# A change to a kernel

A Trainium2 kernel in raw Bass. Each change is traced through the code before it is run; then its result is given, and at the end why.

## The inputs

From the reference program:

~~~python
kernel_name = 'mk_gnn_resnorm_d1_gnn_r8_8cd8c2'
_drawn_inputs = setup_inputs
def setup_inputs(seed: int=0):
    np.random.seed(seed)
    _w = jnp.asarray
    def _rec_inputs():
        import jax
        import jax.numpy as jnp
        _gk = jax.random.key(seed)
        x = -0.000202 + 1 * jax.random.normal(jax.random.fold_in(_gk, 1), (6250, 128), jnp.float32)
        _s = jax.random.randint(jax.random.fold_in(_gk, 2), (100000,), 0, 6250, jnp.int32)
        _d = jax.random.randint(jax.random.fold_in(_gk, 3), (100000,), 0, 6250, jnp.int32)
        _loop = jnp.arange(6250, dtype=jnp.int32)
        src = jnp.concatenate([_s, _d, _loop])
        dst = jnp.concatenate([_d, _s, _loop])
        _o = jnp.argsort(dst, stable=True)
        src = src[_o]
        dst = dst[_o]
        edge_attr_128 = -6.47781e-05 + 0.999943 * jax.random.normal(jax.random.fold_in(_gk, 11), (206250, 128), jnp.float32)
        return (x, src, dst, edge_attr_128)
    x, src, dst, edge_attr_128 = _rec_inputs()
    def _L0_gnn_setup():
        import jax, jax.numpy as jnp
        import numpy as np
        N_NODES = 6250
        N_EDGES = 200000
        F = 128
        UNITS = 128
        def leaky_relu2(x):
            return jnp.where(x > 0, x, 0.2 * x)
        def glorot(key, shape):
            lim = np.sqrt(6.0 / (shape[0] + shape[1]))
            return jax.random.uniform(key, shape, jnp.float32, -lim, lim)
        key = jax.random.key(seed)
        ks = jax.random.split(key, 8)
        node = jax.random.normal(ks[0], (N_NODES, F), jnp.float32)
        edge = jax.random.normal(ks[1], (N_EDGES, F), jnp.float32)
        edge_index = jax.random.randint(ks[2], (N_EDGES, 2), 0, N_NODES, jnp.int64)
        W_lin = glorot(ks[3], (F, UNITS))
        b_lin = jnp.zeros((UNITS,), jnp.float32)
        W_att = glorot(ks[4], (2 * F, UNITS))
        b_att = jnp.zeros((UNITS,), jnp.float32)
        w_alpha = glorot(ks[5], (UNITS, 1))
        return {'node': node, 'edge': edge, 'edge_index': edge_index, 'W_lin': W_lin, 'b_lin': b_lin, 'W_att': W_att, 'b_att': b_att, 'w_alpha': w_alpha}
    _L0_gnn_all = _L0_gnn_setup()
    _L0_gnn_in = {k: v for k, v in _L0_gnn_all.items() if k in ('W_lin', 'b_lin', 'W_att', 'b_att', 'w_alpha')}
    del _L0_gnn_all
    return {'x': x, 'src': src, 'dst': dst, 'edge_attr_128': edge_attr_128, 'L0_gnn_W_lin': _L0_gnn_in['W_lin'], 'L0_gnn_b_lin': _L0_gnn_in['b_lin'], 'L0_gnn_W_att': _L0_gnn_in['W_att'], 'L0_gnn_b_att': _L0_gnn_in['b_att'], 'L0_gnn_w_alpha': _L0_gnn_in['w_alpha']}
def setup_inputs(seed=0):
    import zlib
    import numpy as np
    out = dict(_drawn_inputs(seed))
    spreads = {'L0_gnn_b_lin': (0.0, 0.1), 'L0_gnn_b_att': (0.0, 0.8)}
    factors = {}
    for name, (base, spread) in spreads.items():
        noise = np.random.default_rng([zlib.crc32(name.encode()), seed]).standard_normal(out[name].shape)
        drawn = base * np.exp(spread * noise) if base else spread * noise
        out[name] = jnp.asarray(drawn.astype(out[name].dtype))
    for name, factor in factors.items():
        out[name] = (out[name] * factor).astype(out[name].dtype)
    return out
~~~

## The kernel

This version passes the check below. Parts that the changes do not touch are left out, as marked.

~~~python
from contextlib import ExitStack
import concourse.bass as bass
from concourse import mybir
F32 = mybir.dt.float32
BF16 = mybir.dt.bfloat16
I32 = mybir.dt.int32
U8 = mybir.dt.uint8
ALU = mybir.AluOpType
ACT = mybir.ActivationFunctionType
AX_X = mybir.AxisListType.X
P = 128
BIG = float(2.0 ** 100)
# ... lines 13 to 15 left out
def gnn_kernel(nc, x, src, dst, w_lin, b_lin, w_att, b_att, w_alpha, out):
    N, F = x.shape
# ... lines 18 to 20 left out
    C = 4
    CHUNK = C * P
    PER = 4
    UNIT = P
    U = 8
    R = 2 * F
    PLACE = R + 1
# ... lines 28 to 31 left out
    UNIT_BITS = UNIT.bit_length() - 1
    PAD_PLACES = NB * (UNIT - 1)
    PROWS = -(-PAD_PLACES // W)
    PC = PROWS * W // P
    PAD_ROW = NB * P
# ... lines 37 to 40 left out
    SETS = OPEN + 1
    WINDOWS = W * P // UNIT
    HALVES = 2
    LEFT = HALVES * (NB - 1)
    KEPT = WINDOWS - LEFT
    NO = KEPT // PER
    LEFT_ROWS = LEFT * UNIT // W
    FULL_ROWS = P - LEFT_ROWS
    FROM = [0] + [W * P + n * FULL_ROWS * W for n in range(OPEN)]
    E_L = E - FROM[OPEN]
    ROWS_L, REST_L = E_L // W, E_L % W
    LEFT_AT = [None] + [FULL_ROWS] * (OPEN - 1) + [ROWS_L + 1]
    PADS_FROM = LEFT_AT[OPEN] + LEFT_ROWS
    NL = -(-((E_L + LEFT * UNIT + PAD_PLACES) // UNIT) // PER)
    NCHS = [NO] * OPEN + [NL]
    BEGIN = [NO * s for s in range(SETS)]
    NCH = sum(NCHS)
    EACH_LEFT = LEFT * UNIT // P
    assert F == P and KEPT == NO * PER and LEFT * UNIT == LEFT_ROWS * W and NO <= P and NB <= 50
    assert 0 < REST_L and PADS_FROM % 2 == 1 and 64 < PADS_FROM < 96 and PADS_FROM + PROWS <= P
    assert PAD_ROW % P == 0 and PAD_ROW + P <= 1 << SENDER_BITS and W == CHUNK
    def phases_of(s):
        return PHASES if s == OPEN else PHASES - HALVES.bit_length() + 1
    def runs_of(s):
        return 2 * (phases_of(s) - LOCAL)
    def phase_of(run):
        return LOCAL + (run + 1) // 2
    def stages_of(s, run):
        stages = LOCAL if run % 2 == 0 else (run + 1) // 2
        if run == runs_of(s) - 1:
            stages += LOCAL - UNIT_BITS
        return stages
    starts_in, ends_in, now = [], [], 0
    for run in range(runs_of(OPEN)):
        starts_in.append(now)
        now = (now + (LOCAL * (LOCAL + 1) // 2 if run == 0 else stages_of(OPEN, run))) % 2
        ends_in.append(now)
        now = 1 - now
    PAD_AT = ends_in[0]
    SORTED = [(starts_in[runs_of(s) - 1] + stages_of(s, runs_of(s) - 1)) % 2 for s in range(SETS)]
    PREPARING = 3
    COUNTING = 11
    PADDING = 10
# ... lines 84 to 92 stand in the diff
        ends = []
        for run in range(runs_of(s)):
            step += -(-stages_of(s, run) // 2)
            ends.append(step - 1)
            step += GAP
        return ends
    run_ends = [None] + [run_ends_of(s) for s in range(1, SETS)]
    SORT_FROM, SORTED_AT = [None, 1], [None]
    for s in range(1, SETS):
        SORTED_AT.append(SORT_FROM[s] + run_ends[s][-1])
        SORT_FROM.append(SORTED_AT[s] + 14)
    turn_at = {SORT_FROM[s] + run_ends[s][run] + 1: (s, run) for s in range(1, SETS) for run in range(runs_of(s) - 1)}
    rows_at = {SORTED_AT[s] + 1: s for s in range(1, SETS)}
    windows_at = {SORTED_AT[s] + 2: s for s in range(1, OPEN)}
    order_at = {SORTED_AT[s] + 3: s for s in range(1, OPEN)}
    places_at = {SORTED_AT[s] + 4 + n: (s, n) for s in range(1, OPEN) for n in (0, 1)}
    edges_at = {SORTED_AT[s] + 12: s + 1 for s in range(1, OPEN)}
    scatter_at = {SORTED_AT[s] + 14: s for s in range(1, OPEN)}
    read_at = {SORTED_AT[s] + 18: s for s in range(1, OPEN)}
    left_at = {SORT_FROM[s] + 6: s for s in range(1, SETS)}
    cols_at = {SORTED_AT[s] + 14: s for s in range(1, OPEN)}
    lanes_at = {SORTED_AT[s] + (13 if s < OPEN else 3): s for s in range(1, SETS)}
    store_at = {SORTED_AT[s] + (21 if s < OPEN else 11): s for s in range(1, SETS)}
    senders_at = {SORTED_AT[s] + (16 if s < OPEN else 4): s for s in range(1, SETS)}
    blocks_at = {at + 1: s for at, s in senders_at.items()}
    EMPTY_AT = SORTED_AT[OPEN - 1] + 3
    PADS_AT = SORT_FROM[OPEN] + PREPARING + COUNTING + LOCAL * (LOCAL - 1) // 4 + PADDING - 1
    TOTALS_AT = SORT_FROM[OPEN] + PREPARING + COUNTING + 1
    RAW_AT, LAST_AT, COUNT_AT = 12, 20, 23
    entry_at = {BEGIN[s] + 2: s for s in range(OPEN)}
    absent_at = {BEGIN[s] + 4: s for s in range(OPEN)}
    carry_at = {BEGIN[s] + 6: s for s in range(OPEN)}
    GROUPS = PER
    GROUP = KEPT // GROUPS
    boundary_at = {BEGIN[s + 1] - 3: s for s in range(OPEN)}
    group_at = {BEGIN[s] + NO // GROUPS * (g + 1) + 1: (s, g) for s in range(OPEN) for g in range(GROUPS - 1)}
    X_LESS_AT = 100
    single_no = {k: n for n, k in enumerate(range(ROW_CHUNKS - 1, NCH, ROW_CHUNKS))}
    single_of = {n: k for k, n in single_no.items()}
    units_by_pool = {k: [c for c in range(C) if c < C - 1 or k not in single_no] for k in range(NCH)}
    come = [0] * NCH
    for k in range(NCH):
        come[k] = (come[k - U] if k >= U else 0) + 16 * len(units_by_pool[k])
# ... lines 136 to 138 left out
    for name in (("rows", 0), ("order", 0), ("cols", 0)):
        aside_no[name] = len(aside_no) + 1
    for k in range(NCH):
        for kind, at in (("turn", turn_at), ("rows", rows_at), ("order", order_at), ("cols", cols_at),
# ... lines 143 to 150 left out
    PAIRS = -(-NB // 2)
# ... lines 152 to 154 left out
    table = nc.dram_tensor("qv_table", [(NB + 1) * P, R], F32, kind="Internal").ap()
    BYTES = R * 4
    table_bytes = table.bitcast(U8).rearrange("n r -> (n r)")
    pads_dram = nc.dram_tensor("pads", [P, PC], F32, kind="Internal").ap()
    sorted_dram = [nc.dram_tensor(f"windows{s}", [WINDOWS, UNIT], F32, kind="Internal").ap() for s in range(OPEN)]
    lanes_dram = [nc.dram_tensor(f"lane_list{s}", [P * W], BF16, kind="Internal").ap() for s in range(SETS)]
    with ExitStack() as ctx:
# ... lines 162 to 182 left out
        pad_rows = sb("pad_rows", [P, R], F32)
# ... lines 184 to 186 left out
        single_at = sb("single_at", [P, 2, UNIT], I32)
        single_rows = sb("single_rows", [P, RING_S, PLACE], F32)
# ... lines 189 to 252 left out
        rows = sb("rows", [P, U, C, PLACE], F32)
# ... lines 254 to 266 left out
        early = rows[:].rearrange("p u c r -> p (u c r)")
        qv_out = early[:, 0:4 * R].rearrange("p (s n r) -> p s n r", s=2, r=R)
        xT = early[:, 4 * R:4 * R + 8 * P].rearrange("p (s c) -> p s c", s=2)
# ... lines 270 to 342 left out
        p_ready = sem("p_ready")
        p_staged = sem("p_staged")
        qv_ready = sem("qv_ready")
        qv_stored = [sem("qv_stored0"), sem("qv_stored1")]
        ones_ready = sem("ones_ready")
        pad_rows_ready = sem("pad_rows_ready")
        pad_rows_stored = sem("pad_rows_stored")
        w_cols_ready = sem("w_cols_ready")
        single_found = sem("single_found")
        single_ready = sem("single_ready")
        fetched = [sem(f"fetched{n}") for n in range(COUNTS_S)]
        gathered = [sem(f"gathered{r}") for r in range(U)]
        onehotT_ready = sem("onehotT_ready")
        hidden_done = sem("hidden_done")
        sloped_ready = sem("sloped_ready")
        leaky_ready = sem("leaky_ready")
        masked_done = sem("masked_done")
        unit_low_ready = sem("unit_low_ready")
        new_low_ready = sem("new_low_ready")
        growth_ready = sem("growth_ready")
        weightsT_ready = sem("weightsT_ready")
        weights_done = sem("weights_done")
        weights_ready = sem("weights_ready")
        shrink_ready = sem("shrink_ready")
        low_sums_done = sem("low_sums_done")
        high_sums_done = sem("high_sums_done")
        sums_ready = sem("sums_ready")
        x_less = sem("x_less")
        finish = sem("finish")
        sqrt_done = sem("sqrt_done")
        divided = sem("divided")
        below = sem("below")
        exp_done = sem("exp_done")
        elu_ready = sem("elu_ready")
        summed = sem("summed")
        measured = sem("measured")
        spread = sem("spread")
        normed_a = sem("normed_a")
        normed_v = sem("normed_v")
        stored = sem("stored")
        SLICES = 7
        BY = NB // SLICES
        LEAD = 2
# ... lines 386 to 392 stand in the diff
            word = nc.values_load_multi_w_load_instructions(
                packed[:, k:k + 1],
                engines=(engine,), min_val=0, max_val=(1 << 30) - 1,
                skip_runtime_bounds_check_because="they are four numbers of blocks of eight bits, each below 64")[1][0]
            turn = times.bit_length() - 1
            return [nc.s_assert_within((word & 63) * times if turn > 8 * n else word >> 8 * n - turn & 63 * times,
                                       0, (NB - 1) * times,
                                       skip_runtime_bounds_check_because="they are numbers of blocks, below NB")
                    for n in range(PER)]
        def rows_at_unit(k, c):
            if c == C - 1 and k in single_no:
                return single_rows[:, single_no[k] % RING_S, :]
# ... lines 405 to 410 stand in the diff
        def y_ps(b, n=1):
            return y_places[b // BY % len(y_places)][:, b % BY * F:(b % BY + n) * F]
        block = ctx.enter_context(nc.Block())
        @block.sync
        def _(sp):
            def load_edges(s):
                whole = FULL_ROWS if 0 < s < OPEN else P if s == 0 else ROWS_L
                for side, a in enumerate((src, dst)):
                    sp.dma_start(keys_i[0:whole, side, :],
                                 a[FROM[s]:FROM[s] + whole * W].rearrange("(p c) -> p c", c=W)).then_inc(edges_in[s], 16)
                    if s == OPEN:
                        sp.dma_start(keys_i[ROWS_L:ROWS_L + 1, side, 0:REST_L],
                                     a[E - REST_L:E].rearrange("(p c) -> p c", p=1)).then_inc(edges_in[s], 16)
            load_edges(0)
            sp.wait_ge(filled, 2)
            sp.dma_start(x_sb[:, 0:NB - 1, :],
                         x[0:(NB - 1) * P, :].rearrange("(b p) f -> p b f", p=P)).then_inc(x_in, 16)
            sp.dma_start(x_sb[0:TAIL, NB - 1, :], x[(NB - 1) * P:N, :]).then_inc(x_in, 16)
            for g in range(PAIRS):
                n = min(2, NB - 2 * g)
                sp.wait_ge(qv_ready, g + 1)
                sp.dma_start(table[2 * g * P:(2 * g + n) * P, :].rearrange("(n p) r -> p n r", p=P),
                             qv_out[:, g % 2, 0:n, :]).then_inc(qv_stored[g % 2], 16)
            sp.wait_ge(pad_rows_ready, 3)
            sp.dma_start(table[PAD_ROW:PAD_ROW + P, :], pad_rows[:]).then_inc(pad_rows_stored, 16)
            def read_kept(s):
                sp.wait_ge(scattered, 64 * (s + 1))
                sp.dma_start(kept[0:NO, :], sorted_dram[s][0:KEPT, :].rearrange("(n c) e -> n (c e)", c=PER)).then_inc(kept_in[s], 16)
                sp.dma_start(firsts[0:GROUP, 0, :].bitcast(F32),
                             sorted_dram[s][0:KEPT, 0:1].rearrange("(g m) e -> m (g e)", m=GROUP), allow_slow_non_contiguous=True).then_inc(firsts_in[s], 16)
                following = sorted_dram[s][1:KEPT + 1, 0:1].rearrange("(g m) e -> m (g e)", m=GROUP)
                sp.dma_start(firsts[0:GROUP - 1, 1, :].bitcast(F32), following[0:GROUP - 1, :],
                             allow_slow_non_contiguous=True).then_inc(firsts_in[s], 16)
                sp.dma_start(firsts[GROUP - 1:GROUP, 1, 0:GROUPS - 1].bitcast(F32),
                             following[GROUP - 1:GROUP, 0:GROUPS - 1], allow_slow_non_contiguous=True).then_inc(firsts_in[s], 16)
            def store_lanes(s):
                sp.wait_ge(lanes_ready, s + 1)
                n = NCHS[s]
                sp.dma_start(lanes_dram[s][0:n * W].rearrange("(n w) -> n w", w=W), lane_rows[0:n, :]).then_inc(lanes_stored[s], 16)
            sp.wait_ge(cleared, 5)
            sp.wait_ge(aside_ps, aside_no["rows", 0])
            load_edges(1)
            read_kept(0)
            store_lanes(0)
            def lanes_of(k):
                s, n = place(k)
# ... lines 457 to 462 left out
                             ).then_inc(lanes_in[k % LANE_RING], 16)
            def besides(k):
                if k == RAW_AT:
                    sp.wait_ge(raw_ready, 1)
                    sp.dma_start(rows_i[0:ROWS_L, :], src[FROM[OPEN]:E - REST_L].rearrange("(p c) -> p c", c=W)).then_inc(raw_in, 16)
                    sp.dma_start(rows_i[ROWS_L:ROWS_L + 1, 0:REST_L],
                                 src[E - REST_L:E].rearrange("(p c) -> p c", p=1)).then_inc(raw_in, 16)
                if k in edges_at:
                    s = edges_at[k]
                    sp.wait_ge(aside_ps, aside_no["rows", s - 1])
                    if s == OPEN:
                        sp.wait_ge(emptied, 2)
                    load_edges(s)
                if k in read_at:
                    read_kept(read_at[k])
                if k in left_at:
                    s = left_at[k]
                    sp.wait_ge(prepared[s], 2)
                    sp.dma_start(keys[LEFT_AT[s]:LEFT_AT[s] + LEFT_ROWS, 0, :],
                                 sorted_dram[s - 1][KEPT:WINDOWS, :].rearrange("(n c) e -> n (c e)", c=PER)).then_inc(left_in, 16)
                    if s == OPEN:
                        sp.dma_start(left[:].bitcast(F32), sorted_dram[s - 1][KEPT:WINDOWS, :].rearrange("w e -> (w e)").rearrange(
                            "(p n) -> p n", n=EACH_LEFT)).then_inc(counts_in, 16)
                if k in store_at:
                    store_lanes(store_at[k])
                if k == PADS_AT + 6:
                    sp.wait_ge(pads_ready, 1)
                    sp.dma_start(pads_dram[:], pad_out[:]).then_inc(pads_stored, 16)
                if k == PADS_AT + 7:
                    sp.wait_ge(pads_stored, 16)
                    sp.dma_start(keys[PADS_FROM:PADS_FROM + PROWS, PAD_AT, :],
                                 pads_dram[:].rearrange("p c -> (p c)").rearrange("(q w) -> q w", w=W)).then_inc(pads_in, 16)
            starts = None
            def fetch_rows(k):
                nonlocal starts
                n = k // ROW_CHUNKS
                if n not in single_of:
                    return
                s, row = place(single_of[n])
                first, end = ROWS_TO[k % ROW_CHUNKS:k % ROW_CHUNKS + 2]
                if first == 0:
                    sp.wait_ge(single_ready, s + 1)
                    if n >= RING_S:
# ... lines 506 to 515 stand in the diff
            sp.wait_ge(qv_stored[0], 16 * (PAIRS - PAIRS // 2))
            sp.wait_ge(qv_stored[1], 16 * (PAIRS // 2))
            sp.wait_ge(pad_rows_stored, 16)
            for k in range(NCH):
                lanes_of(k)
                besides(k)
                fetch_rows(k)
            for first, end in BATCHES:
                last = min(end * BY, NB - LAST_V)
                sp.wait_ge(normed_a, last)
                sp.dma_start(out[first * BY * P:last * P, :].rearrange("(b p) f -> p b f", p=P),
                             x_sb[:, first * BY:last, :]).then_inc(stored, 16)
            sp.wait_ge(normed_v, LAST_V)
            sp.dma_start(out[(NB - LAST_V) * P:(NB - 1) * P, :].rearrange("(b p) f -> p b f", p=P),
                         x_sb[:, NB - LAST_V:NB - 1, :]).then_inc(stored, 16)
            sp.dma_start(out[(NB - 1) * P:N, :], x_sb[0:TAIL, NB - 1, :]).then_inc(stored, 16)
            sp.wait_ge(qv_stored[0], 16 * (PAIRS - PAIRS // 2))
            sp.wait_ge(qv_stored[1], 16 * (PAIRS // 2))
            sp.wait_ge(stored, 16 * (len(BATCHES) + 2))
        @block.gpsimd
        def _(pool):
            g = nc.gpsimd
            g.iota(block_i[:], pattern=[[1, NB + 1]], base=0, channel_multiplier=0).then_inc(consts, 1)
            g.iota(part_i[:], pattern=[[0, 1]], base=0, channel_multiplier=1).then_inc(consts, 1)
            g.iota(pad_i[:], pattern=[[1, PC]], base=0, channel_multiplier=PC).then_inc(consts, 1)
            g.iota(window_i[:], pattern=[[1, PER]], base=0, channel_multiplier=PER).then_inc(consts, 1)
            g.iota(places_i[:], pattern=[[1, KEPT]], base=0, channel_multiplier=0).then_inc(parts_made, 1)
            pool.wait_ge(filled, 4)
            for t, one in ((identf, 1.0), (other, 0.0)):
                g.affine_select(out=t[:], in_=t[:], compare_op=ALU.not_equal, fill=one, base=0,
                                pattern=[[-1, P]], channel_multiplier=1).then_inc(consts, 1)
            pool.wait_ge(weights_in, 11 * 16)
            low, high = slice(32, 64), slice(64, 96)
            g.tensor_copy(bias_parts[:], bias_f[:]).then_inc(bias_split, 1)
            pool.wait_ge(bias_split, 1)
            for at in (low, high):
                g.tensor_tensor(bias_f[at, :], bias_f[at, :], bias_parts[at, :], ALU.subtract).then_inc(bias_split, 1)
            pool.wait_ge(bias_split, 3)
            for at in (low, high):
                g.tensor_copy(bias_parts[at, :], bias_f[at, :]).then_inc(bias_split, 1)
            pool.wait_ge(bias_split, 5)
            g.tensor_tensor(bias_f[high, :], bias_f[high, :], bias_parts[high, :], ALU.subtract).then_inc(bias_split, 1)
            pool.wait_ge(bias_split, 6)
# ... lines 559 to 565 left out
            def scatter(s):
                pool.wait_ge(aside_out, aside_no["rows", s])
                pool.wait_ge(placed, s + 1)
                pool.nop(nofuse=True)
                for c in range(PER):
                    g.indirect_dma_start(
                        out=sorted_dram[s], out_offset=bass.IndirectOffsetOnAxis(ap=place_i[:, c:c + 1], axis=0),
                        in_=rows_of[:, c * UNIT:(c + 1) * UNIT], in_offset=None,
                    ).then_inc(scattered, 16)
            scatter(0)
            pool.wait_ge(qv_stored[0], 16 * (PAIRS - PAIRS // 2))
            pool.wait_ge(qv_stored[1], 16 * (PAIRS // 2))
            pool.wait_ge(pad_rows_stored, 16)
            def gather(k):
                s, n = place(k)
                if n == 0:
                    pool.wait_ge(unpacked, s + 1)
                if k >= U:
                    pool.wait_ge(high_sums_done, k - U + 1)
                pool.nop(nofuse=True)
                for c in units_by_pool[k]:
                    g.indirect_dma_start(
                        out=rows[:, k % U, c, 0:R], out_offset=None, in_=table,
                        in_offset=bass.IndirectOffsetOnAxis(ap=senders[:, s % 2, c * P + n:c * P + n + 1], axis=0),
# ... lines 590 to 595 left out
        def _(act):
# ... lines 597 to 612 left out
            def table_pair(g):
# ... lines 614 to 617 left out
                if g >= 2:
                    act.wait_ge(qv_stored[g % 2], g // 2 * 16)
# ... lines 620 to 646 left out
            def rows_out(s):
                if s:
                    act.wait_ge(scattered, 64 * min(s, OPEN))
                    aside_copy(("rows", s), rows_of[:], aside)
                else:
                    act.wait_ge(turned, 2 * (runs_of(0) - 1) + 1)
                    a.activation(rows_of[:], weights_ps, ACT.Copy).then_inc(aside_out, 1)
            def columns_out(s):
                aside_copy(("cols", s), columns[:].rearrange("p (c n) -> p c n", n=P)[:, :, 0:NO],
                           aside.rearrange("p (c n) -> p c n", n=P)[:, :, 0:NO])
            rows_out(0)
            for g in TABLE_LAST:
                table_pair(g)
            def stage_p(k):
                s, n = place(k)
                if n == 0:
                    act.wait_ge(blk_packed, 4 * (s + 1))
                of = blocks_of(mybir.EngineType.Activation, k, F)
                if k >= 2:
                    act.wait_ge(hidden_done, k - 1)
                for c in range(C):
                    last = a.activation(p_unit[:, k % 2, c * F:(c + 1) * F], p_all[:, bass.ds(of[c], F)], ACT.Copy)
                last.then_inc(p_staged, 1)
            def slope(k):
                act.wait_ge(hidden_done, k + 1)
                if k >= 2:
                    act.wait_ge(leaky_ready, k - 1)
                a.activation(sloped[:, k % 2, :], hidden_ps[:, k % 2, :], ACT.Copy, scale=SLOPE).then_inc(sloped_ready, 1)
            def weigh(k):
                if k >= 2:
                    act.wait_ge(weights_done, k - 1)
                act.wait_ge(new_low_ready, k + 1)
                at = place(k)[1] * 2 * PER + 2
                for n in range(PER):
                    unit = slice(n * UNIT, (n + 1) * UNIT)
                    last = a.activation(weightsT[:, k % 2, unit], masked_ps[:, k % 2, unit], ACT.Exp,
                                        bias=peaks[:, at + 2 * n:at + 2 * n + 1])
                last.then_inc(weightsT_ready, 1)
            def lessen(k):
                act.wait_ge(growth_ready, k + 1)
                if k >= 4:
                    act.wait_ge(sums_ready, (k - 3) * PER)
                a.activation(shrink[:, k % 4, :], growth[:, k % 4, :], ACT.Exp, scale=-1.0).then_inc(shrink_ready, 1)
            def copy_weights(k):
                act.wait_ge(weights_done, k + 1)
# ... lines 692 to 700 stand in the diff
                slope(k)
                stage_p(k + 2)
                if k >= 2:
                    lessen(k - 2)
            copy_weights(0)
            def step(k):
                if k + 2 < NCH:
                    weigh(k + 2)
                if k + 4 < NCH:
                    slope(k + 4)
                if k + 1 < NCH:
                    copy_weights(k + 1)
                if k + 2 < NCH:
# ... lines 714 to 719 stand in the diff
                    s, run = turn_at[k]
                    act.wait_ge(aside_ps, aside_no["turn", (s, run)])
                    piece_out(s, run, aside, keys[:, 1 - ends_in[run], :]).then_inc(aside_out, 1)
                if k in rows_at:
                    rows_out(rows_at[k])
                if k in cols_at:
                    columns_out(cols_at[k])
                if k == TOTALS_AT:
                    aside_copy(("totals", OPEN), sign_sums[:], aside[:, 0:NB + 1])
                if k in absent_at:
                    aside_copy(("absent", absent_at[k]), absent[:], aside[0:NB, 0:1], scale=-1.0, bias=1.0)
                if k in group_at:
                    group_out(*group_at[k])
                if k in boundary_at:
                    s = boundary_at[k]
                    group_out(s, GROUPS - 1)
                    aside_copy(("lows", s), lows_T[:], aside[0:NB, 0:P])
                    aside_copy(("old", s), lows_at[:, 0:NCHS[s + 1] * PER, 0], aside[:, 0:NCHS[s + 1] * PER])
                if COUNT_AT <= k < COUNT_AT + NB:
                    b = k - COUNT_AT
                    act.wait_ge(signed, b + 1)
                    act.wait_ge(raw_ready, 3)
                    a.activation(counting[:], last_blocks[:], ACT.Sign, bias=thresholds[:, b + 1:b + 2],
                                 accum_out=signs[:, b + 1:b + 2]).then_inc(signed, 1)
                b = (k - X_LESS_AT) * X_STEP
                if 0 <= b < NB:
                    at = slice(b, min(b + X_STEP, NB))
                    a.activation(x_sb[:, at, :], x_sb[:, at, :], ACT.Copy, bias=-1.0).then_inc(x_less, 1)
            def group_out(s, g):
                aside_copy(("group", (s, g)), peaks_T[0:GROUP, g, :], aside[0:GROUP, 0:P])
            for k in range(NCH):
                step(k)
            for g in range(SLICES):
                at = slice(g * BY, (g + 1) * BY)
                act.wait_ge(divided, g + 1)
                a.activation(elu_work[:, at, :], sums[:, at, 0:F], ACT.Relu, scale=-1.0).then_inc(below, 1)
                act.wait_ge(below, g + 1)
                a.activation(elu_work[:, at, :], elu_work[:, at, :], ACT.Exp, scale=-1.0).then_inc(exp_done, 1)
            for n, (first, end) in enumerate(BATCHES):
                at = slice(first * BY, end * BY)
                act.wait_ge(spread, 3 * n + 1)
                a.activation(recip[:, at], recip[:, at], ACT.Sqrt).then_inc(sqrt_done, 1)
                act.wait_ge(spread, 3 * n + 3)
                for b in range(first * BY, min(end * BY, NB - LAST_V)):
# ... lines 764 to 766 left out
        def _(pe):
# ... lines 768 to 790 left out
            def table_pair(g):
                if g % 2 == 0 and g // 2 + 1 < QUADS:
                    turn_x(g // 2 + 1)
                if g + 1 < PAIRS:
# ... lines 795 to 812 left out
            def turn_rows(s):
# ... lines 814 to 816 left out
                aside_free(("rows", s))
# ... lines 818 to 834 left out
            def choose_senders():
                pe.wait_ge(aside_out, aside_no["rows", 0])
                pe.wait_ge(parts_made, 5)
                for c in range(PER):
                    pe.wait_ge(chosen_ready, c + 1)
                    for h in (0, 1):
                        mm = t.matmul(weights_ps[:, 0:KEPT], sender_parts[:, h, c * UNIT:(c + 1) * UNIT], chosen[:, c, 0:KEPT],
# ... lines 842 to 849 left out
            def hidden(k):
# ... lines 851 to 855 left out
                if k in single_no:
                    pe.wait_ge(*fetched_in(single_no[k]))
# ... lines 858 to 879 left out
            def unit_sums(k, first, end, done):
                pe.wait_ge(weights_ready, k + 1)
                if k >= 1:
                    pe.wait_ge(sums_ready, (k - 1) * PER + end)
                for c in range(first, end):
# ... lines 885 to 889 left out
            def high_sums(k):
                unit_sums(k, PER // 2, PER, high_sums_done)
            pe.wait_ge(p_ready, PAIRS)
            pe.wait_ge(qv_ready, PAIRS)
# ... lines 894 to 961 left out
            def add_up(a, g, start):
                for first, n in ((0, 4), (4, BY - 4)):
                    b = g * BY + first
# ... lines 965 to 970 left out
            for g in range(SLICES):
                pe.wait_ge(elu_ready, g + 1)
                add_up(elu_work, g, False).then_inc(summed, 1)
                if g + 1 < SLICES:
# ... lines 975 to 978 left out
        def _(dve):
# ... lines 980 to 987 left out
            v.memset(single_rows[:, :, R:PLACE], 1.0).then_inc(filled, 1)
# ... lines 989 to 1013 left out
            v.tensor_scalar(pad_row_bit[:], pad_col[:], P - 1, MARK | PAD_ROW, ALU.bitwise_and,
# ... lines 1015 to 1017 left out
            def pack_keys(s, packing):
                first, second = keys_i[packing, 0, :], keys_i[packing, 1, :]
                v.tensor_scalar(first, first, SENDER_BITS, MARK, ALU.logical_shift_left, ALU.bitwise_or).then_inc(prepared[s], 1)
                dve.wait_ge(prepared[s], 1)
                v.tensor_tensor(first, first, second, ALU.bitwise_or).then_inc(prepared[s], 1)
# ... lines 1023 to 1042 left out
            def find_windows(s):
                n = 7 * s
                dve.wait_ge(aside_ps if s == 0 else aside_out, aside_no["rows", s])
# ... lines 1046 to 1076 left out
            def split_senders():
                dve.wait_ge(aside_out, aside_no["rows", 0])
# ... lines 1079 to 1095 left out
            def find_lanes(s):
                if s:
                    dve.wait_ge(lanes_stored[s - 1], 16)
                if s < OPEN:
# ... lines 1100 to 1104 left out
                    if s >= 2:
                        dve.wait_ge(*fetched_in(max(n for k, n in single_no.items() if place(k)[0] == s - 2)))
                    v.tensor_scalar(single_at[0:NO, s % 2, :], kept_i[0:NO, (PER - 1) * UNIT:PER * UNIT], (1 << SENDER_BITS) - 1,
                                    None, ALU.bitwise_and).then_inc(single_found, 1)
                    dve.wait_ge(single_found, s + 1)
                    v.tensor_scalar(single_at[0:NO, s % 2, :], single_at[0:NO, s % 2, :], float(BYTES), None,
                                    ALU.mult).then_inc(single_ready, 1)
                else:
                    dve.wait_ge(aside_out, aside_no["rows", s])
# ... lines 1114 to 1117 left out
                    v.tensor_scalar(lane_rows[:], kept_i[:], float(PAD_ROW), float(P), ALU.is_ge, ALU.mult).then_inc(lanes_made, 1)
                    dve.wait_ge(lanes_made, s + 3)
                    v.tensor_tensor(lane_rows[:], lane_rows[:], bits[:], ALU.add).then_inc(lanes_ready, 1)
                    dve.wait_ge(*fetched_in(max(n for k, n in single_no.items() if place(k)[0] == s - 2)))
                    v.tensor_scalar(single_at[:, s % 2, :], kept_i[:, (PER - 1) * UNIT:PER * UNIT], float(BYTES), None,
                                    ALU.mult).then_inc(single_ready, 1)
# ... lines 1124 to 1126 left out
            def find_senders(s):
# ... lines 1128 to 1131 left out
                if s >= 2:
                    dve.wait_ge(high_sums_done, BEGIN[s - 1])
                v.tensor_scalar(senders_of[:, s % 2, 0:NCHS[s], :], columns_of(s), (1 << SENDER_BITS) - 1, None,
                                ALU.bitwise_and).then_inc(unpacked, 1)
            def find_blocks(s):
# ... lines 1137 to 1151 left out
                first = BEGIN[s] * PER
                later = fresh_at[:, first + 1:first + units, 0]
                v.memset(fresh_at[:, first:first + 1, 0], 0.5 * BIG).then_inc(fresh_ready, 1)
# ... lines 1155 to 1179 left out
            def empty_last():
                dve.wait_ge(aside_ps, aside_no["rows", OPEN - 1])
                v.memset(keys_i[:, 0, :], PAD_ROW + P - 1).then_inc(emptied, 1)
                v.memset(keys_i[:, 1, :], PAD_ROW).then_inc(emptied, 1)
            def empty_raw():
                dve.wait_ge(scattered, 64)
                v.memset(rows_i, PAD_ROW).then_inc(raw_ready, 1)
# ... lines 1187 to 1211 left out
            def padding():
# ... lines 1213 to 1216 left out
                v.tensor_scalar(nb_i[:], twice[:], 0.5, float(UNIT - 1), ALU.mult, ALU.add).then_inc(based, 1)
# ... lines 1218 to 1223 left out
                v.scalar_tensor_tensor(out=need[:], in0=nb_f[:], scalar=float(UNIT), in1=edges_of[:],
# ... lines 1225 to 1313 left out
            def within(now, done, mirrored=False):
# ... lines 1315 to 1319 left out
                for n in range(small + LEAD):
                    for h, stage in ((0, n), (1, n - LEAD)):
                        if 0 <= stage < small:
# ... lines 1323 to 1325 left out
                            end = stage == small - 1
                            compare(keys[:, side, at], keys[:, 1 - side, at], PIECE >> (stage + 1)).then_inc(
                                run_done[0] if end else compared[0], 1)
                            if not end:
# ... lines 1330 to 1333 left out
            for run in range(1, runs_of(0)):
# ... lines 1335 to 1337 left out
                if run % 2:
                    stages = phase - LOCAL
                    for h in (0, 1):
                        side = [keys[:, n, h * PIECE:(h + 1) * PIECE] for n in (now, 1 - now)]
                        dve.wait_ge(turn_out, 2 * (run - 1) + h + 1)
                        for n in range(stages):
                            if n:
                                dve.wait_ge(compared[0], done)
                            end = n == stages - 1
                            compare(side[n % 2], side[1 - n % 2], 1 << (stages - 1 - n)).then_inc(
                                run_done[0] if end else compared[0], 1)
                            if not end:
                                done += 1
                    if run == runs_of(0) - 1:
                        dve.wait_ge(run_done[0], 2 * runs_of(0))
                        now = (now + stages) % 2
                        for stage in range(LOCAL - 1, UNIT_BITS - 1, -1):
                            if stage < LOCAL - 1:
                                dve.wait_ge(compared[0], done)
                            end = stage == UNIT_BITS
                            compare(keys[:, now, :], keys[:, 1 - now, :], 1 << stage).then_inc(
                                run_done[0] if end else compared[0], 1)
                            now, done = 1 - now, done if end else done + 1
# ... lines 1361 to 1373 left out
            dve.wait_ge(qv_stored[0], 16 * (PAIRS - PAIRS // 2))
            dve.wait_ge(qv_stored[1], 16 * (PAIRS // 2))
            v.memset(rows[:, :, :, R:PLACE], 1.0).then_inc(ones_ready, 1)
# ... lines 1377 to 1391 left out
            def lowest(k):
                dve.wait_ge(masked_done, k + 1)
                n = place(k)[1]
                v.tensor_reduce(lows_at[:, n * PER:(n + 1) * PER, 1], masked_ps[:, k % 2, :].rearrange("p (i e) -> p i e", i=PER), AX_X,
                                ALU.max, negate=True).then_inc(unit_low_ready, 1)
            def new_peaks(k):
                s, n = place(k)
# ... lines 1399 to 1406 left out
                first = peaks[:, at:at + 1]
                v.tensor_tensor_scan(peaks[:, at + 1:at + 1 + 2 * PER], fresh[:, k * (2 * PER):(k + 1) * (2 * PER)],
                                     lows[:, at:at + 2 * PER], first, ALU.max, ALU.min).then_inc(new_low_ready, 1)
            def grow(k):
# ... lines 1411 to 1413 left out
                at = place(k)[1] * 2 * PER + 1
                pairs = peaks[:, at:at + 2 * PER].rearrange("p (u t) -> p u t", t=2)
                v.tensor_tensor(growth[:, k % 4, :], pairs[:, :, 0], pairs[:, :, 1], ALU.subtract).then_inc(growth_ready, 1)
            def add_sums(k, i, of):
# ... lines 1418 to 1420 left out
                if i == PER // 2:
                    dve.wait_ge(high_sums_done, k + 1)
                if k >= 1 or i:
                    dve.wait_ge(sums_ready, k * PER + i)
                at = sums[:, bass.ds(of[i], 1), :].rearrange("p a f -> p (a f)")
# ... lines 1426 to 1437 left out
            def besides(k):
                nonlocal sorting_now, steps
# ... lines 1440 to 1465 left out
            def step(k):
                if k + 2 < NCH:
                    lowest(k + 2)
                s, n = place(k)
                if n == 0:
                    dve.wait_ge(blk_packed, 4 * (s + 1))
                of = blocks_of(mybir.EngineType.DVE, k)
                add_sums(k, 0, of)
                if k + 2 < NCH:
                    new_peaks(k + 2)
                add_sums(k, 1, of)
                if k + 3 < NCH:
                    leaky_relu(k + 3)
                besides(k)
                add_sums(k, 2, of)
                if k + 2 < NCH:
                    grow(k + 2)
                if k + 5 < NCH:
                    make_onehot(k + 5)
                add_sums(k, 3, of)
            for k in range(NCH):
                step(k)
            dve.wait_ge(sums_ready, NCH * PER)
            v.tensor_scalar(recip[:], sums[:, :, F], 1e-12, None, ALU.max).then_inc(finish, 1)
            dve.wait_ge(finish, 1)
            v.reciprocal(recip[:], recip[:]).then_inc(finish, 1)
            dve.wait_ge(finish, 2)
            def divide(g):
                at = slice(g * BY, (g + 1) * BY)
                n = sums[:, at, 0:F]
                v.tensor_tensor(n, n, recip[:, at].unsqueeze(2).to_broadcast([P, BY, F]), ALU.mult).then_inc(divided, 1)
            def elu(g):
                at = slice(g * BY, (g + 1) * BY)
                dve.wait_ge(exp_done, g + 1)
                v.scalar_tensor_tensor(out=elu_work[:, at, :], in0=sums[:, at, 0:F], scalar=1.0, in1=elu_work[:, at, :],
                                       op0=ALU.add, op1=ALU.max).then_inc(elu_ready, 1)
            def measure(g):
                dve.wait_ge(summed, g + 1)
                for b in range(g * BY, (g + 1) * BY):
                    last = v.bn_stats(stats[:, b, :], y_ps(b))
                last.then_inc(measured, 1)
                dve.wait_ge(measured, 2 * g + 1)
                for b in range(g * BY, (g + 1) * BY):
                    last = v.bn_aggr(moments[:, b, :], stats[:, b, :])
                last.then_inc(measured, 1)
            for g in range(4):
                divide(g)
            dve.wait_ge(divided, 1)
# ... lines 1514 to 1524 stand in the diff
                v.tensor_scalar(recip[:, at], moments[:, at, 1], EPS, None, ALU.add).then_inc(spread, 1)
                dve.wait_ge(sqrt_done, n + 1)
                v.reciprocal(recip[:, at], recip[:, at]).then_inc(spread, 1)
                dve.wait_ge(spread, 3 * n + 2)
                v.scalar_tensor_tensor(out=offset[:, at], in0=moments[:, at, 0], scalar=-1.0, in1=recip[:, at],
                                       op0=ALU.mult, op1=ALU.mult).then_inc(spread, 1)
            for b in range(NB - LAST_V, NB):
                v.tensor_scalar(x_sb[:, b, :], y_ps(b), moments[:, b, 0:1], recip[:, b:b + 1],
                                ALU.subtract, ALU.mult).then_inc(normed_v, 1)
_INS = ["x", "src", "dst", "L0_gnn_W_lin", "L0_gnn_b_lin", "L0_gnn_W_att", "L0_gnn_b_att", "L0_gnn_w_alpha"]
def kernel(**inputs):
    import numpy as _np
    import concourse.bacc as _bacc
    from concourse import mybir as _mybir
    from concourse.bass_utils import run_bass_kernel_spmd as _run
    nc = _bacc.Bacc("TRN2", target_bir_lowering=False, num_devices=1)
    arrays, args = {}, []
    for name in _INS:
        a = _np.ascontiguousarray(inputs[name])
        arrays[f"in_{name}"] = a
        args.append(nc.dram_tensor(f"in_{name}", a.shape, _mybir.dt.from_np(a.dtype), kind="ExternalInput").ap())
    shape = inputs["x"].shape
    args.append(nc.dram_tensor("out_0", shape, F32, kind="ExternalOutput").ap())
    gnn_kernel(nc, *args)
    r = _run(nc, [arrays], core_ids=[0])
    return r.results[0]["out_0"]
~~~

## The check

Each version is built for the chip and then run in the instruction-level simulator with its race detector on. The run must end, and the outputs must be finite and agree with the reference within bounds. A version can fail by a data race, a semaphore race, a deadlock, NaN or inf, wrong values, a read of memory that it has not written, or a refusal by the build. The simulator fills memory that was never written with NaN and refuses most reads of bytes that still belong to an earlier tile. The race detector takes semaphore waits and drains, with what follows from them, as order. Queue order serves between TensorE's matmuls and transposes, except in the row-tile case below; on another engine it does not order a compute instruction's write after an earlier compute instruction's read, whatever the distance. It also counts as data races, when nothing orders them, two engines on one PSUM bank and 32-partition quadrant, reads included; two matmuls from different row tiles of one tiling mode into one bank and quadrant; and two Pool instructions in which different Q7 cores both read or both write the same 16 partitions, the cores being counted from each operand's start partition. A wait on an engine's compute instruction covers its earlier compute instructions. Most reads of SBUF or PSUM bytes last written under another tensor's name are refused, padding included.

## Change 1, to the kernel above

~~~diff
--- before.py
+++ after.py
@@ -84,9 +84,13 @@
     GAP = 1
     LANE_RING = 4
     ROWS_EACH = 8
-    ROW_CHUNKS = 13
-    ROWS_TO = [UNIT * n // ROW_CHUNKS for n in range(ROW_CHUNKS + 1)]
+    ROW_CHUNKS = 11
+    BY_ACT = 3 * ROWS_EACH
+    BY_SP = UNIT - BY_ACT
+    ROWS_TO = [BY_SP * n // ROW_CHUNKS for n in range(ROW_CHUNKS + 1)]
+    ACT_ROWS_TO = [BY_SP + BY_ACT * n // ROW_CHUNKS for n in range(ROW_CHUNKS + 1)]
     RING_S = 2
+    ROWS_AHEAD = 6
     COUNTS_S = 4
     def run_ends_of(s):
         step = PREPARING + LOCAL * (LOCAL - 1) // 4 + (COUNTING + PADDING if s == OPEN else 0)
@@ -386,7 +390,7 @@
         FILLS = 9
         X_STEP = 4
         assert SLICES * BY == NB
-        BATCHES = [(0, 3), (3, 5), (5, 6), (6, 7)]
+        BATCHES = [(0, 2), (2, 4), (4, 6), (6, 7)]
         LAST_V = 3
         assert BATCHES[-1][1] * BY == NB
         def blocks_of(engine, k, times=1):
@@ -405,6 +409,12 @@
             return rows[:, k % U, c, :]
         def fetched_in(n):
             return fetched[n % COUNTS_S], (n // COUNTS_S + 1) * UNIT * 16
+        def row_addresses(k, r, engine):
+            s, row = place(k)
+            return nc.values_load_multi_w_load_instructions(
+                single_at[row:row + 1, s % 2, r:r + ROWS_EACH], engines=(engine,), min_val=0,
+                max_val=(PAD_ROW + P - 1) * BYTES,
+                skip_runtime_bounds_check_because="they are rows of the table, times the bytes of a row")[1]
         def place(k):
             s = min(k // NO, OPEN)
             return s, k - BEGIN[s]
@@ -506,10 +516,7 @@
                         sp.wait_ge(high_sums_done, single_of[n - RING_S] + 1)
                 for r in range(first, end):
                     if r % ROWS_EACH == 0:
-                        starts = nc.values_load_multi_w_load_instructions(
-                            single_at[row:row + 1, s % 2, r:r + ROWS_EACH], engines=(mybir.EngineType.SP,), min_val=0,
-                            max_val=(PAD_ROW + P - 1) * BYTES,
-                            skip_runtime_bounds_check_because="they are rows of the table, times the bytes of a row")[1]
+                        starts = row_addresses(single_of[n], r, mybir.EngineType.SP)
                     sp.dma_start(single_rows[r:r + 1, n % RING_S, 0:R].bitcast(U8),
                                  table_bytes[bass.ds(starts[r % ROWS_EACH], BYTES)].rearrange("(a r) -> a r", a=1)
                                  ).then_inc(fetched_in(n)[0], 16)
@@ -692,9 +699,31 @@
                 if k >= 2:
                     act.wait_ge(high_sums_done, k - 1)
                 a.activation(weights[:, k % 2, :], weights_ps, ACT.Copy).then_inc(weights_ready, 1)
+            starts = None
+            def fetch_rows(k):
+                nonlocal starts
+                n = k // ROW_CHUNKS
+                if n not in single_of:
+                    return
+                first, end = ACT_ROWS_TO[k % ROW_CHUNKS:k % ROW_CHUNKS + 2]
+                if k % ROW_CHUNKS == 0:
+                    act.wait_ge(single_ready, place(single_of[n])[0] + 1)
+                    if n >= RING_S:
+                        act.wait_ge(high_sums_done, single_of[n - RING_S] + 1)
+                for r in range(first, end):
+                    if r % ROWS_EACH == 0:
+                        starts = row_addresses(single_of[n], r, mybir.EngineType.Activation)
+                    a.dma_start(single_rows[r:r + 1, n % RING_S, 0:R].bitcast(U8),
+                                table_bytes[bass.ds(starts[r % ROWS_EACH], BYTES)].rearrange("(a r) -> a r", a=1)
+                                ).then_inc(fetched_in(n)[0], 16)
+            act.wait_ge(qv_stored[0], 16 * (PAIRS - PAIRS // 2))
+            act.wait_ge(qv_stored[1], 16 * (PAIRS // 2))
+            act.wait_ge(pad_rows_stored, 16)
             act.wait_ge(p_ready, PAIRS)
             for k in range(2):
                 stage_p(k)
+            for k in range(ROWS_AHEAD):
+                fetch_rows(k)
             for k in range(4):
                 if k >= 2:
                     weigh(k - 2)
@@ -714,6 +743,7 @@
                     lessen(k + 2)
                 if k + 6 < NCH:
                     stage_p(k + 6)
+                fetch_rows(k + ROWS_AHEAD)
                 besides(k)
             def besides(k):
                 if k in turn_at:
@@ -1514,11 +1544,13 @@
             elu(0)
             for n, (first, end) in enumerate(BATCHES):
                 for g in range(first, end):
-                    if g + 4 < SLICES:
-                        divide(g + 4)
+                    if g < 2:
+                        divide(4 + 2 * g)
                     if g + 1 < SLICES:
                         dve.wait_ge(divided, g + 2)
                         elu(g + 1)
+                    if g == 0:
+                        divide(5)
                     measure(g)
                 at = slice(first * BY, end * BY)
                 dve.wait_ge(measured, 2 * end)
~~~

### Trace

1. The diff, in order.
 - Constants: `ROW_CHUNKS` 13 to 11, new `BY_ACT`, `BY_SP`, `ACT_ROWS_TO`, `ROWS_AHEAD`. These move `single_no`, `single_of`, `units_by_pool`, `come`.
 - `BATCHES`: the slices whose statistics are finished together.
 - `row_addresses`: register loads from `single_at`.
 - SP: uses that helper, now for rows 0 to 103.
 - ACT: new `fetch_rows`, three waits for the table, six calls ahead, one call per step. It writes `single_rows` and increments `fetched`.
 - DVE tail: order of `divide`.

2. Numbers: NB = 49, W = 512, NO = 104, OPEN = 3. FROM[3] = 65536 + 2·53248 = 172032, E_L = 34218, ROWS_L = 66, PADS_FROM = 91 (odd, as asserted). NL = 103, so NCH = 415 and BEGIN = 0, 104, 208, 312. Single chunks are 10 + 11n, n = 0..36, the last being 406. Before there were 31, now 37.

3. Are all 128 rows fetched once? `BY_ACT` = 24, `BY_SP` = 104. `ROWS_TO` = 0, 9, 18, 28, ..., 104; `ACT_ROWS_TO` = 104, 106, 108, 110, 112, 114, 117, 119, 121, 123, 125, 128. Loads fall on r = 0, 8, ..., 96 for SP and 104, 112, 120 for ACT, since 104 = 13·8. The last slice is 120:128. `starts` survives between calls through `nonlocal`, and every residue r % 8 is loaded before use. Each unit still gets 128 increments of 16, which is what `(n // COUNTS_S + 1) * UNIT * 16` expects. The two engines write disjoint partitions.

4. Are the operands legal? The Trainium skill's DMA page allows plain DMAs from ACT on the hardware path. The source is DRAM, the destination one partition of SBUF. ACT already takes register loads through `blocks_of(mybir.EngineType.Activation, k, F)`. `place` is defined below `row_addresses` but called only later. The largest count is n = 36: 10·2048 = 20480, against 16384 before; the Trainium skill does not state a ceiling, and the value fits fifteen bits. Register pressure on ACT rises by eight live addresses; no printed line gives a limit.

5. Who writes what ACT reads? The table is covered by `qv_stored[0]` at 16·13, `qv_stored[1]` at 16·12 and `pad_rows_stored` at 16, the waits SP and Pool use. `single_at` is covered by `act.wait_ge(single_ready, place(single_of[n])[0] + 1)` at the first chunk of each n. Could these startup waits hang? `stage_p(0)` already needs `blk_packed`, and lanes for chunk 0 need SP past its table stores and `store_lanes(0)`, so ACT asks for nothing that waits on its own `slope`. The order of the DVE calls before its loop is left out, but `find_lanes(0)` must precede the first onehot in any case.

6. Ring reuse of `single_rows`: ACT begins n at step 11n − 6 and overwrites the slot of chunk 11n − 12. It waits `high_sums_done` ≥ 11n − 11. In that same step `copy_weights(k + 1)` has already waited for `high_sums_done` ≥ 11n − 6. The wait is met on arrival, and it covers PE's earlier reads of that slot. For n = 2 that is step 16, chunk 10, count 11. It neither hangs nor races.

7. Can increments of n + 4 meet a wait meant for n? Issuing n + 4 requires the high sums of single n + 2, hence PE's passage through `fetched_in(n + 2)` and, before it, n. Both engines make that wait. So the count of n is complete first. The late DVE waits (n = 8 at set 2, n = 17 at set 3) are for totals already reached.

8. Does PE wait on rows that ACT will issue only after PE moves? Last rows for chunk k = 11n + 10 go out in ACT step k − 6, directly after `stage_p(k)`. The hidden stage of k takes the staged p of k, so it already depends on that point. Waits ahead of it in the step concern `slope(k - 2)` and older work. In the prologue rows for chunks 0 to 5 are issued before `slope(0)`, and `fetch_rows(6)` is in step 0. At the end `fetch_rows(420)` gives n = 38, not in `single_of`, and returns.

9. Set changes. `run_ends_of(1)` ends at 74, so SORTED_AT = 75, 163 and, with 21 more preparation steps, 177 + 106 = 283. `lanes_at` = 88, 176, 286. The first singles of sets 1, 2, 3 are 109, 208, 318; ACT asks for their addresses at steps 93, 192, 302 and SP at 99, 198, 308. All follow the DVE steps by at least five, and DVE step 88 needs ACT only to about `slope(91)`, issued in step 87. Overwriting `single_at` slot 0 at DVE 176 waits for n = 8 (chunk 98) complete, slot 1 at 286 for n = 17 (chunk 197). Those totals include ACT's DMAs, each issued after its register load, so the loads are ordered too.

10. Does the new period put an SP wait in the way of a single chunk? `edges_at` = 87 and 175, both 10 mod 11, so the last rows follow those waits. They wait for the turned rows of steps near 76 and 164 and for `emptied` at 166; 175 is nine steps later, more than the printed lead of about five. `read_at` 93, 181, `store_at` 96, 184, 294, `left_at` 7, 95, 183 and pads 224, 225 are not single chunks. No cycle appears.

11. DVE tail. Divides run 0, 1, 2, 3, then 4 and 5 at g = 0, then 6 at g = 1: ascending, so counts of `divided` mean the same slices. Could batch 0 hang? It ends after g = 1 and waits `sqrt_done`; ACT reaches its square root only after all seven slices, needing `divided` ≥ 7. `divide(6)` is issued at g = 1 before that, so it is met. With the old order it would have been missing; the reordering closes it.

12. `recip` is overwritten per batch: slices 0,1 after a wait for `divided` ≥ 3, slices 2,3 after ≥ 5, slices 4,5 after ≥ 7, slice 6 later. Reads by the divides are thus done. `stored` totals 16·(4 + 2), matching four batches. The last batch and LAST_V are unchanged, so the bank split of blocks 46 to 48 stays.

13. PSUM places of y: their number and PE's reuse wait are left out. Slices 0 to 2 are normalised no later in slice order than before (after 1, 1, 3 against 2, 2, 2, with slice 2 one later); slice 4 moves from after 4 to after 5. Slice 2 delayed to after 3 blocks only a reuse by slice 3 or less. The old first batch held three slices at once, so at least three places exist, and slice 2's place is next wanted by slice 5 at the earliest.

14. Weighing: the riskiest access is ACT's DMA into `single_rows` six chunks ahead; it is closed by its `high_sums_done` wait, already implied by `copy_weights`, with `fetched` closing the read side. No fault follows from the printed lines; the remainder is in hidden PE tail waits and ACT registers. The forecast is a pass.

Verdict before the run: it passes the check (chance of passing: 84 in 100).

### Result

The version passed the check. It also gave the right result on a Trainium2 chip.

## Why change 1 passed

A near version deadlocked:

~~~text
DeadlockException: Deadlock detected!
simulate(): machine quiescent with 55 timeline(s) still parked — deadlock:
  core 0 I-13090: parked on SemWait { wait: SyncWait { sync_type: semaphore, id: 222, ant_name: Some("normed_a"), wait_mode: sem_ge_imm, wait_value: Some(14), wait_reg: None }, receive_overhead_ns: 0 }
  core 0 I-45082: parked on SemWait { wait: SyncWait { sync_type: semaphore, id: 215, ant_name: Some("divided"), wait_mode: sem_ge_imm, wait_value: Some(7), wait_reg: None }, receive_overhead_ns: 8 }
[cut]
~~~

From that version to this one:

~~~diff
--- before.py
+++ after.py
@@ -1545,9 +1545,11 @@
             for n, (first, end) in enumerate(BATCHES):
                 for g in range(first, end):
-                    if g + 4 < SLICES:
-                        divide(g + 4)
+                    if g < 2:
+                        divide(4 + 2 * g)
                     if g + 1 < SLICES:
                         dve.wait_ge(divided, g + 2)
                         elu(g + 1)
+                    if g == 0:
+                        divide(5)
                     measure(g)
                 at = slice(first * BY, end * BY)
~~~

The tail could most easily have broken where `BATCHES` ends its first batch after slice 1. DVE then stops at `dve.wait_ge(sqrt_done, n + 1)`. ACT issues its first `ACT.Sqrt` only after its loop over all seven slices, the last trip of which needs `act.wait_ge(divided, g + 1)` at 7. So all seven divides must be issued before DVE reaches that stop.

The new order does this: divides 0 to 3 come first, `divide(4 + 2 * g)` gives 4 at g = 0 and 6 at g = 1, and `if g == 0:` adds 5 between them.

The near version kept `divide(g + 4)`, which reaches only 5 by g = 1; slice 6 would come at g = 2, past the wait for the square root. Its message fits: one instruction is parked on `divided` at 7, and SP's first output store on `normed_a` at 14, the two slices of seven blocks. The DVE wait on `sqrt_done` is likely among the cut lines. The rule comes from the code's waits and the message.

The added ACT fetch is held by `act.wait_ge(high_sums_done, single_of[n - RING_S] + 1)` and `single_ready`. The pass and the chip result agree with it.

The trace in hindsight. Step 11 decided it: `divide(6)` at g = 1 precedes the first wait on `sqrt_done`, and the old order would have lacked it, which the near version's run confirms. Step 13 is false in "Slices 0 to 2 are normalised no later in slice order than before": slice 2 moves from after slice 2 to after slice 3. Its count of y places is an inference, since `y_places` and PE's waits on them are left out. Step 9's sort times rest on `LOCAL` and the number of phases, also left out; with 9 and 16 they recount to 75, 163 and 283. The result settles the doubts about ACT's registers, the count of 20480 and PE's hidden tail waits, for this version.

To carry over. When batches of a pipeline's tail are cut shorter, check that everything the other engine's earlier loop waits for is issued before the first wait on that engine's later loop.
